# A change to a kernel

A Trainium2 kernel in Tile for eight cores. Each change is traced through the code before it is run; then its result is given, and at the end why.

## The inputs

From the reference program:

~~~python
kernel_name = 'mk_adaln_d1_jaxref_r4_151434'
_drawn_inputs = setup_float32
def setup_float32(seed: int=0):
    np.random.seed(seed)
    _w = jnp.asarray
    def _L0_attn_setup():
        import jax, jax.numpy as jnp
        import numpy as np
        import math
        B, S, DIM, HEADS = (2, 512, 256, 16)
        def _alibi_slopes(n_heads):
            def pow2_slopes(n):
                start = 2 ** (-2 ** (-(math.log2(n) - 3)))
                return [start * start ** i for i in range(n)]
            if math.log2(n_heads).is_integer():
                slopes = pow2_slopes(n_heads)
            else:
                closest = 2 ** math.floor(math.log2(n_heads))
                slopes = pow2_slopes(closest)
                slopes += pow2_slopes(2 * closest)[0::2][:n_heads - closest]
            return np.asarray(slopes, dtype=np.float32).reshape(n_heads, 1, 1)
        key = jax.random.key(0)
        k1, k2, k3 = jax.random.split(key, 3)
        x = jax.random.normal(k1, (B, S, DIM), dtype=jnp.float32)
        W_qkv = jax.random.normal(k2, (3 * DIM, DIM), dtype=jnp.float32) * 0.02
        W_o = jax.random.normal(k3, (DIM, DIM), dtype=jnp.float32) * 0.02
        return {'x': x, 'W_qkv': W_qkv, 'W_o': W_o}
    _L0_attn_in = _L0_attn_setup()
    def _L0_ffn_setup():
        import jax, jax.numpy as jnp
        import numpy as np
        D_MODEL = 256
        D_HIDDEN = 1024
        N_EXPERTS = 8
        B, S = (2, 512)
        key = jax.random.key(0)
        ks = jax.random.split(key, 4)
        sd = 1.0 / np.sqrt(D_MODEL)
        sh = 1.0 / np.sqrt(D_HIDDEN)
        return {'x': jax.random.normal(ks[0], (B, S, D_MODEL), dtype=jnp.float32), 'Wg': jax.random.normal(ks[1], (D_MODEL, N_EXPERTS), dtype=jnp.float32) * sd, 'bg': jnp.zeros((N_EXPERTS,), dtype=jnp.float32), 'W1': jax.random.normal(ks[2], (N_EXPERTS, D_MODEL, D_HIDDEN), dtype=jnp.float32) * sd, 'b1': jnp.zeros((N_EXPERTS, D_HIDDEN), dtype=jnp.float32), 'W2': jax.random.normal(ks[3], (N_EXPERTS, D_HIDDEN, D_MODEL), dtype=jnp.float32) * sh, 'b2': jnp.zeros((N_EXPERTS, D_MODEL), dtype=jnp.float32)}
    _L0_ffn_in = _L0_ffn_setup()
    _L0_c = _w((lambda *s: np.random.randn(*s).astype(np.float32) * 0.05)(2, 256))
    _L0_wmod = _w((lambda *s: np.random.randn(*s).astype(np.float32) * 0.05)(256, 6 * 256) * 256 ** (-0.5))
    _d = {'L0_attn_x': _L0_attn_in['x'], 'L0_attn_W_qkv': _L0_attn_in['W_qkv'], 'L0_attn_W_o': _L0_attn_in['W_o'], 'L0_ffn_Wg': _L0_ffn_in['Wg'], 'L0_ffn_bg': _L0_ffn_in['bg'], 'L0_ffn_W1': _L0_ffn_in['W1'], 'L0_ffn_b1': _L0_ffn_in['b1'], 'L0_ffn_W2': _L0_ffn_in['W2'], 'L0_ffn_b2': _L0_ffn_in['b2'], 'L0_c': _L0_c, 'L0_wmod': _L0_wmod}
    _x0 = _d['L0_attn_x']
    _d['L0_attn_x'] = jax.random.normal(jax.random.fold_in(jax.random.key(0), 1), (2, 2048, 256), dtype=_x0.dtype)
    del _x0
    return _d
def setup_float32(seed=0):
    import zlib
    import numpy as np
    out = dict(_drawn_inputs(seed))
    spreads = {'L0_ffn_bg': (0.0, 0.1), 'L0_ffn_b1': (0.0, 0.465), 'L0_ffn_b2': (0.0, 0.321)}
    factors = {'L0_attn_W_qkv': 3.097, 'L0_attn_W_o': 3.676}
    for name, (base, spread) in spreads.items():
        noise = np.random.default_rng([zlib.crc32(name.encode()), seed]).standard_normal(out[name].shape)
        drawn = base * np.exp(spread * noise) if base else spread * noise
        out[name] = jnp.asarray(drawn.astype(out[name].dtype))
    for name, factor in factors.items():
        out[name] = (out[name] * factor).astype(out[name].dtype)
    return out
def setup_inputs():
    return {k: jnp.asarray(v).astype(jnp.bfloat16) for k, v in setup_float32(0).items()}
~~~

## The kernel

This version passes the check below. Parts that the changes do not touch are left out, as marked.

~~~python
import numpy as np
import ml_dtypes
import concourse.bass as bass
from concourse import mybir
BF = mybir.dt.bfloat16
F32 = mybir.dt.float32
AF = mybir.ActivationFunctionType
OP = mybir.AluOpType
AX = mybir.AxisListType
ET = mybir.EngineType
NPBF = ml_dtypes.bfloat16
B, S, D, H, HD = 2, 2048, 256, 16, 16
E, HID = 8, 1024
# ... lines 14 to 27 stand in the diff
        for j in grp:
            if j < nb:
                unit.append((j, o, 512 - 32 * j))
                o += 512 - 32 * j
        if unit:
            units.append(unit)
    return units
def rounds_of(t):
    banks = [(t, g, u) for g in range(4) for u in head_units(NB[4 * t + g])]
    banks.sort(key=lambda z: (z[2][0][0], z[1]))
    return [banks[i:i + 2] for i in range(0, len(banks), 2)]
def consts(nc):
    c = {}
    c["ident"] = np.eye(128, dtype=np.float32)
    c["tri"] = np.triu(np.ones((128, 128), np.float32))
    c["ones"] = np.ones((128, 128), np.float32)
    c["iota"] = np.tile(np.arange(128, dtype=np.float32), (128, 1))
    c["ramp"] = np.tile(np.arange(8, 0, -1, dtype=np.float32), (128, 4))
    pos = np.arange(S, dtype=np.float64)
    bias = np.zeros((4, 4, 2, S), np.float32)
    for t in range(4):
        for g in range(4):
            v = (-np.float32(SLOPES[4 * t + g]) * pos).astype(np.float32)
            hi = v.astype(NPBF).astype(np.float32)
# ... lines 52 to 59 stand in the diff
        o += c[n].shape[1]
    big = np.concatenate([c[n] for n in order], 1).astype(NPBF)
    p = np.arange(128)[None, :]
    i = np.arange(128)[:, None] % 32
    mask = np.stack([np.where(p > 4 * i + r, -30000.0, 0.0) for r in range(4)]).astype(np.float32)
    colv = np.zeros((128, 1), np.float32)
# ... lines 66 to 73 stand in the diff
    x, Wqkv, Wo = ins["L0_attn_x"], ins["L0_attn_W_qkv"], ins["L0_attn_W_o"]
# ... lines 75 to 81 stand in the diff
            return wp.tile(shape, dt, name=name, tag=tag or name)
        def big():
            return ps.tile([128, 2, 512], F32, name="S", tag="S", bufs=3)
        def bigb():
            return ps.tile([128, 2, 512], BF, name="Sb", tag="S", bufs=3)
        def small():
            return ps.tile([128, 512], F32, name="O", tag="O", bufs=1)
        def accum():
            return ps.tile([128, 512], F32, name="A", tag="A", bufs=1)
        pid = nc.sync.partition_id()
        r = pid % 4
        cT = sb([128, 2], BF, "cT")
        cbig = sb([128, cbig_d.shape[1]], BF, "cbig")
        cf = sb([128, cf_d.shape[1]], F32, "cf")
        maskt = sb([128, 128], BF, "maskt")
        xq = sb([128, 4, D], BF, "xq")
        xk = [sb([128, 4, D], BF, f"xk{c}") for c in range(4)]
        wqn = sb([128, 6, D], BF, "wqn")
        wm = sb([128, 2, 6 * D], BF, "wm")
        won = sb([128, 2, D], BF, "won")
        w1 = sb([128, E, 2, HID], BF, "w1")
        w2 = sb([128, E, 8, D], BF, "w2")
        wg = sb([128, 2, E], BF, "wg")
        bgr = sb([1, E], BF, "bgr")
        b1n = sb([64, 128], BF, "b1n")
        b2b = sb([128, E, D], BF, "b2b")
        KT = [sb([128, S], BF, f"KT{t}") for t in range(4)]
        KW = [128 * max(NB[4 * t:4 * t + 4]) for t in range(4)]
        for t in range(4):
            (nc.vector if t < 2 else nc.gpsimd).memset(KT[t][:, 0:KW[t]], 0.0)
        xv = x[0].rearrange("(t p r) d -> p t r d", r=4, p=128)
        xkv = x[0].rearrange("(t p) d -> p t d", p=128)
        nc.scalar.dma_start(out=xk[0][:], in_=xkv[:, 0:4, :])
        nc.scalar.dma_start(out=cT[:], in_=cc_[0].rearrange("(k p) -> p k", p=128), allow_slow_non_contiguous=True)
        nc.scalar.dma_start(out=cbig[:, 0:160], in_=cbig_d[:, 0:160])
        nc.sync.dma_start(out=xq[:].unsqueeze(2), in_=xv[:, :, bass.ds(r, 1), :])
        nc.scalar.dma_start(out=wm[:, :, 0:512], in_=wmod.rearrange("(k p) n -> p k n", p=128)[:, :, 0:512])
        nc.scalar.dma_start(out=cf[:], in_=cf_d[:, :])
        nc.sync.dma_start(out=wqn[:], in_=Wqkv.rearrange("(b p) d -> p b d", p=128))
        nc.sync.dma_start(out=cbig[:, 160:], in_=cbig_d[:, 160:])
        for t in range(2):
            for g in range(4):
                nc.sync.dma_start(out=KT[t][32 * g + 16:32 * g + 18, 0:KW[t]], in_=cbias_d[t, g, :, 0:KW[t]])
        nc.sync.dma_start(out=maskt[:].unsqueeze(1), in_=cmask_d.rearrange("m p i -> p m i")[:, bass.ds(r, 1), :])
        for c in range(1, 4):
            nc.sync.dma_start(out=xk[c][:], in_=xkv[:, 4 * c:4 * c + 4, :])
        nc.sync.dma_start(out=wm[:, :, 512:], in_=wmod.rearrange("(k p) n -> p k n", p=128)[:, :, 512:])
        for t in range(2, 4):
            for g in range(4):
                nc.sync.dma_start(out=KT[t][32 * g + 16:32 * g + 18, 0:KW[t]], in_=cbias_d[t, g, :, 0:KW[t]])
        nc.sync.dma_start(out=won[:], in_=Wo.rearrange("(b p) d -> p b d", p=128))
        nc.sync.dma_start(out=wg[:], in_=Wg.rearrange("(k p) e -> p k e", p=128))
        nc.sync.dma_start(out=bgr[:], in_=bg[:].unsqueeze(0))
        nc.sync.dma_start(out=b1n[:], in_=b1.rearrange("e (c p) -> (e c) p", p=128))
        nc.sync.dma_start(out=b2b[:], in_=b2[:, :].unsqueeze(0).to_broadcast([128, E, D]))
        for e in range(E):
            nc.sync.dma_start(out=w1[:, e], in_=W1[e].rearrange("(k p) h -> p k h", p=128))
            nc.sync.dma_start(out=w2[:, e], in_=W2[e].rearrange("(c p) d -> p c d", p=128))
        def cst(n):
            o, w = offs[n]
            return cbig[:, o:o + w]
        ident, tri, ones, iota = cst("ident"), cst("tri"), cst("ones"), cst("iota")
        ramp = cst("ramp").rearrange("p (t e) -> p t e", e=E)
        eye32 = cst("eye32")
        identf, colv = cf[:, 0:128], cf[:, 128:129]
        wqkT = sb([128, 2, 8, 128], BF, "wqkT")
        wvT = sb([128, 2, D], BF, "wvT")
        negh = sb([128, 8], F32, "negh")
        hTq = sb([128, 2, 512], BF, "hTq")
        hTa = sb([128, 4, 2, 512], BF, "hTa")
        hT = [hTa[:, c] for c in range(4)]
        QT = [sb([128, 512], BF, f"QT{t}") for t in range(4)]
        Va = sb([128, 4, 4, H, 32], BF, "Va")
        V = [Va[:, c] for c in range(4)]
        OnT = sb([128, 4, 512], BF, "OnT")
# ... lines 157 to 162 left out
        sbT, cbT = modT[:, 6:8], modT[:, 8:10]
        gb = sb([128, D], F32, "gb")
        spb = sb([128, 2, 3, 128], BF, "spb")
        wop = sb([128, 2, 4, 4, 32], BF, "wop")
        woT = sb([128, 4, D], BF, "woT")
        wgf = sb([128, 2, E], F32, "wgf")
        wgm = sb([128, 2, E], F32, "wgm")
# ... lines 170 to 172 left out
        lgb = sb([128, E], F32, "lgb")
        b1T = sb([128, 64], F32, "b1T")
        def mod_cols(lo, hi):
            pm = small()
            for n in range(lo, hi):
# ... lines 178 to 180 left out
            nc.vector.tensor_reduce(modT[:, lo:hi], pm[:, 3 * lo:3 * hi].rearrange("p (n t) -> p n t", t=3), AX.X, OP.add)
        def gate(dst, src, shape, nm):
            sg = tp.tile(shape, F32, name="sg" + nm, bufs=1)
            nc.vector.tensor_scalar(sg[:], src, 0.0, 2.0, OP.is_ge, OP.mult)
            ab = tp.tile(shape, F32, name="ab" + nm, bufs=1)
            cp = tp.tile(shape, F32, name="cp" + nm, bufs=1)
            nc.vector.tensor_copy(cp[:], src)
            nc.vector.scalar_tensor_tensor(ab[:], cp[:], -1.0, cp[:], OP.mult, OP.max)
            nc.vector.tensor_scalar(ab[:], ab[:], 0.25, None, OP.max)
            nc.vector.scalar_tensor_tensor(dst, sg[:], -1.0, ab[:], OP.add, OP.mult)
        def ln_stats(src, nt, nm):
            st = tp.tile([128, nt, 6], F32, name="st" + nm)
            mv = tp.tile([128, nt, 2], F32, name="mv" + nm)
            for t in range(nt):
                nc.vector.bn_stats(st[:, t, :], src[:, t, :])
            for t in range(nt):
                nc.vector.bn_aggr(mv[:, t, :], st[:, t, :])
            return mv, nt, nm
        def ln_rs(mv, nt, nm):
            ve = tp.tile([128, nt], F32, name="ve" + nm)
            nc.vector.tensor_scalar(ve[:], mv[:, :, 1], EPS, None, OP.add)
            rs = tp.tile([128, nt], F32, name="rs" + nm)
            nc.gpsimd.tensor_tensor(rs[:], ve[:], negh[:, 0:nt], OP.pow)
            return mv, rs, nt, nm
        def ln_nb(mv, rs, nt, nm):
            nb_ = tp.tile([128, nt], F32, name="nb" + nm)
            nc.vector.scalar_tensor_tensor(nb_[:], mv[:, :, 0], -1.0, rs[:], OP.mult, OP.mult)
            return rs, nb_
        def ln_fin(*a):
            return ln_nb(*ln_rs(*a))
        def ln_norm(src, rs, nb_, engs):
            xn = tp.tile([128, 4, D], BF, name="xn", bufs=3)
            for t in range(4):
                engs[t].tensor_scalar(xn[:, t, :], src[:, t, :], rs[:, t:t + 1], nb_[:, t:t + 1], OP.mult, OP.add)
            return xn
        def ln_T(xn, dst, pts=None):
            if pts is None:
                pt = ps.tile([128, 2, 512], BF, name="pt", tag="O", bufs=1)
                halves = [pt[:, 0, :], pt[:, 1, :]]
            else:
                halves = [p[:] for p in pts]
            for dh in range(2):
                for t in range(4):
                    nc.tensor.transpose(halves[dh][:, 128 * t:128 * t + 128], xn[:, t, 128 * dh:128 * dh + 128], ident)
            for dh in range(2):
                if pts is not None and dh == 0:
                    nc.scalar.activation(dst[:, dh, :], halves[dh], AF.Identity, bias=modT[:, dh:dh + 1], scale=modT[:, 2 + dh:3 + dh])
                else:
                    nc.vector.tensor_scalar(dst[:, dh, :], halves[dh], modT[:, 2 + dh:3 + dh], modT[:, dh:dh + 1], OP.mult, OP.add)
        def q_proj(t, pq=None, act=False):
            pq = pq or small()[:]
            for dh in range(2):
                nc.tensor.matmul(pq, wqkT[:, dh, t, :], hTq[:, dh, :], start=(dh == 0), stop=(dh == 1))
            if act:
# ... lines 235 to 242 stand in the diff
            for dh in range(2):
                nc.tensor.matmul(pk[:, 0:w], wqkT[:, dh, 4 + t, :], hT[c][:, dh, 0:w], start=(dh == 0), stop=(dh == 1))
            cs = slice(512 * c, 512 * c + w)
            nc.vector.tensor_tensor(KT[t][:, cs], pk[:, 0:w], KT[t][:, cs], OP.add)
        def v_proj(c, half):
            pv = small()
            for uu in range(2):
                u = 2 * half + uu
                for dh in range(2):
                    nc.tensor.matmul(pv[:, 256 * uu:256 * uu + 256], hT[c][:, dh, 128 * u:128 * u + 128],
                                     wvT[:, dh, :], start=(dh == 0), stop=(dh == 1))
            nc.vector.tensor_copy(V[c][:, 2 * half:2 * half + 2, :, 0:16].rearrange("p u h c -> p (u h) c"),
                                  pv[:].rearrange("p (h c) -> p h c", c=16))
# ... lines 256 to 266 stand in the diff
                        nc.tensor.matmul(sp[:, a, o:o + w], KT[t][32 * g:32 * g + 32, 128 * j:128 * j + 128],
                                         QT[t][32 * g:32 * g + 32, 32 * j:512], start=True, stop=False)
                for a, (t, g, u) in enumerate(rd):
                    if i < len(u):
                        o = u[i][1]
                        nc.tensor.matmul(sp[:, a, o:o + 32], maskt[32 * g:32 * g + 32, :], eye32[32 * g:32 * g + 32, :],
                                         start=False, stop=True)
            P_[n] = P = pp.tile([128, 2, 512], BF, name="P")
            fill = [u[-1][1] + u[-1][2] for _, _, u in rd]
            if len(rd) == 2 and fill[0] == fill[1]:
                nc.scalar.activation(P[:, :, 0:fill[0]], sp[:, :, 0:fill[0]], AF.Exp)
            else:
                for a, f in enumerate(fill):
# ... lines 280 to 286 stand in the diff
                            todo.append((n, a, t, g, u[i]))
            todo.sort(key=lambda z: z[2])
            for n, a, t, g, (j, o, w) in todo:
                if t not in acc_:
                    acc_[t] = accum()
                seen[t, g] += 1
                left[t] -= 1
# ... lines 294 to 318 stand in the diff
            for n in range(2):
                nc.vector.tensor_scalar(wop[:, n, :, :, 0:16].rearrange("p t g c -> p (t g) c"),
                                        won[:, n, :].rearrange("p (h c) -> p h c", c=16), gaT[:, n:n + 1], None, OP.mult)
        def prep_wo(half):
            pwo = ps.tile([128, 512], BF, name="pwo", tag="O", bufs=1)
            for tt in range(2):
                for n in range(2):
                    nc.tensor.transpose(pwo[:, 256 * tt + 128 * n:256 * tt + 128 * n + 128],
                                        wop[:, n, 2 * half + tt].rearrange("p g c -> p (g c)"), ident)
            nc.vector.tensor_copy(woT[:, 2 * half:2 * half + 2].rearrange("p t n -> p (t n)"), pwo[:])
        def prep_b():
            mod_cols(6, 10)
            nc.vector.tensor_scalar(modT[:, 8:10], modT[:, 8:10], 1.0, None, OP.add)
            nc.vector.tensor_copy(wgf[:], wg[:])
            for k in range(2):
                nc.vector.tensor_scalar(wgm[:, k, :], wgf[:, k, :], cbT[:, k:k + 1], None, OP.mult)
            nc.vector.tensor_copy(sbB[:], sbT.unsqueeze(2).to_broadcast([128, 2, 128]))
            nc.vector.tensor_copy(bgf[:], bgr[:])
        def prep_lgb():
            plb = small()
            for k in range(2):
                nc.tensor.matmul(plb[:, 0:E], sbB[:, k, :], wgf[:, k, :], start=(k == 0), stop=False)
            nc.tensor.matmul(plb[:, 0:E], onesf[:], bgf[:], start=False, stop=True)
            nc.vector.tensor_copy(lgb[:], plb[:, 0:E])
        def prep_b1():
            pb1 = ps.tile([128, 64], BF, name="pb1", tag="O", bufs=1)
            nc.tensor.transpose(pb1[:], b1n[:], ident[0:64, 0:64])
            nc.vector.tensor_copy(b1T[:], pb1[:])
        def prep_gb():
            pgb = small()
# ... lines 349 to 351 left out
            gate(gb[:], pgb[:, 0:256], [128, D], "b")
        xn, st_ = {}, {}
        def task_T(c):
            return lambda: ln_T(xn[c], hT[c])
        def task_k(t, c):
            return lambda: k_proj(t, c)
        def task_v(c):
            return lambda: (v_proj(c, 0), v_proj(c, 1))
        def task_s(c):
            def run():
                mv = ln_stats(xk[c], 4, "k")
                xn[c] = ln_rs(*mv)
            return run
        def task_sh(c, half):
            def run():
                if half == 0:
                    st_[c] = (tp.tile([128, 4, 6], F32, name="stk"), tp.tile([128, 4, 2], F32, name="mvk"))
                st, mv = st_[c]
                for t in (2 * half, 2 * half + 1):
                    nc.vector.bn_stats(st[:, t, :], xk[c][:, t, :])
                for t in (2 * half, 2 * half + 1):
                    nc.vector.bn_aggr(mv[:, t, :], st[:, t, :])
                if half:
                    xn[c] = ln_rs(mv, 4, "k")
            return run
        def task_n(c):
            def run():
                mv, rs, _, _ = xn[c]
# ... lines 380 to 397 left out
        with tc.manual_schedule(engines={ET.PE, ET.Activation, ET.DVE, ET.Pool}):
# ... lines 399 to 413 left out
            nc.gpsimd.memset(wqkT[:], 0.0)
            for c in range(2):
                nc.gpsimd.memset(V[c][:, :, :, 16:32], 1.0)
            nc.vector.memset(onesf[:], 1.0)
            pwarm = small()
            def warmup(n):
                for _ in range(n):
                    nc.tensor.matmul(pwarm[:], warm[:, 0:128], warm[:], start=True, stop=True)
            def bank(tag):
                return ps.tile([128, 512], BF, name="pb" + tag, tag=tag, bufs=3 if tag == "S" else 1)
            def bankf():
                return ps.tile([128, 512], F32, name="pfS", tag="S", bufs=3)
            warmup(12)
            ln0 = ln_rs(*ln_stats(xk[0], 4, "k"))
            lnq = ln_rs(*ln_stats(xq, 4, "k"))
            pw = bigb()
            for n in range(4):
                for dh in range(2):
                    nc.tensor.transpose(pw[:, dh, 128 * n:128 * n + 128], wqn[:, n, 128 * dh:128 * dh + 128], ident)
            nc.scalar.copy(wqkT[:].rearrange("p h t (g c) -> p h (t g) c", c=32)[:, :, :, 0:16],
                           pw[:].rearrange("p h (x c) -> p h x c", c=16))
            pw2 = bigb()
            for n in range(2):
                for dh in range(2):
                    nc.tensor.transpose(pw2[:, dh, 128 * n:128 * n + 128], wqn[:, 4 + n, 128 * dh:128 * dh + 128], ident)
# ... lines 439 to 443 left out
            xn[0] = ln_norm(xk[0], *ln_nb(*ln0), [nc.vector] * 4)
            nc.vector.tensor_reduce(modT[:, 0:4], pm0[:, 0:12].rearrange("p (n t) -> p n t", t=3), AX.X, OP.add)
            nc.vector.tensor_scalar(modT[:, 2:4], modT[:, 2:4], 1.0, None, OP.add)
            warmup(4)
            ln_T(xn[0], hT[0], [bank("S"), bank("O")])
            nc.scalar.copy(wvT[:], pw2[:, :, 0:256])
            xnq = ln_norm(xq, *ln_nb(*lnq), [nc.vector, nc.vector, nc.gpsimd, nc.vector])
            k_proj(0, 0, bankf()[:])
            ln_T(xnq, hTq, [bank("A"), bank("S")])
            q_proj(0, bankf()[:], True)
            k_proj(1, 0)
            q_proj(1, accum()[:], True)
            qk(0)
            qk(1)
            xn[1] = ln_rs(*ln_stats(xk[1], 4, "k"))
            v_proj(0, 0)
            task_n(1)()
            v_proj(0, 1)
            for c in range(2, 4):
                nc.gpsimd.memset(V[c][:, :, :, 16:32], 1.0)
            nc.gpsimd.memset(wop[:], 0.0)
            nc.gpsimd.tensor_copy(spb[:], sparts[:].unsqueeze(3).to_broadcast([128, 2, 3, 128]))
            N = len(rounds)
            for m in range(0, N + 1, 2):
                for n in (m + 2, m + 3):
                    if n < N:
                        qk(n)
                pv([n for n in (m - 1, m) if 0 <= n < N])
                if m // 2 < len(steps):
                    for f in steps[m // 2]:
                        f()
                if norms and m // 2 >= 13:
                    norms.pop(0)()
            for f in norms:
                f()
        flips = [0]
        def flip(shape=(128, 512), dt=F32):
            flips[0] ^= 1
# ... lines 482 to 552 stand in the diff
            gl = tp.tile([128, 8, CAP], BF, name="gl", bufs=2)
            nc.scalar.activation(gl[:], hb[:], AF.Gelu)
            py = flip()
# ... lines 556 to 567 stand in the diff
        with tc.collective(replica_groups=[list(range(8))], shared_outs=[every[:]], sems=1) as col:
            (recv,) = col.sems
            inc = col.remote_dma_broadcast_einops(every[:], fin[:], remote_sem=recv, repeat="R p t d -> S p R t d")
            col.wait_inc(recv, inc, acquire=[every[:]])
        for b_ in range(2):
            ov = out[b_].rearrange("(t p r) d -> p t r d", p=128, r=4)
            for rr in range(4):
                nc.sync.dma_start(out=ov[:, :, rr, :], in_=every[:, 4 * b_ + rr])
~~~

## The check

Each version is built for the chip and then run in the instruction-level simulator with its race detector on. The run must end, and the outputs must be finite and agree with the reference within bounds. A version can fail by a data race, a semaphore race, a deadlock, NaN or inf, wrong values, a read of memory that it has not written, or a refusal by the build. The simulator fills memory that was never written with NaN and refuses most reads of bytes that still belong to an earlier tile. Tile gives a tile its slot at its first write; tiles of one tag take their slots in the order in which the code first writes them, while other ready work may be reordered; a deadlock over slots is found when the kernel is built.

## Change 1, to the kernel above

~~~diff
--- before.py
+++ after.py
@@ -14,14 +14,14 @@
 CAP = 128
 EPS = 1e-5
 SLOPES = [2.0 ** (-0.5 * (h + 1)) for h in range(H)]
-NB = [1, 1, 2, 2, 3, 4, 6, 8, 12, 16, 16, 16, 16, 16, 16, 16]
+NB = [1, 1, 2, 2, 3, 4, 6, 8, 16, 16, 16, 16, 16, 16, 16, 16]
 def input_shard_spec():
     return {
         "L0_attn_x": ("core_a", None, None),
         "L0_c": ("core_a", None),
     }
 def head_units(nb):
-    groups = [(j,) for j in range(8)] + [(8, 9), (10, 11, 12), (13, 14, 15)]
+    groups = [(j,) for j in range(8)] + [(8, 9), (10, 11), (12, 13, 14, 15)]
     units = []
     for grp in groups:
         unit, o = [], 0
@@ -52,8 +52,9 @@
             lo = (v - hi).astype(NPBF).astype(np.float32)
             for part, val in enumerate((hi, lo)):
                 bias[t, g, part] = val
+    c["blk"] = np.array([[float(p // 32 == g and p % 32 < 16) for g in range(4)] for p in range(128)], np.float32)
     c["eye32"] = np.tile(np.eye(32, dtype=np.float32), (4, 1))
-    order = ["ident", "eye32", "tri", "ones", "iota", "ramp"]
+    order = ["ident", "eye32", "tri", "ones", "iota", "ramp", "blk"]
     offs, o = {}, 0
     for n in order:
         offs[n] = (o, c[n].shape[1])
@@ -66,8 +67,18 @@
     for g in range(4):
         colv[32 * g + 16] = 1.0
         colv[32 * g + 17] = 1.0
-    f = np.concatenate([np.eye(128, dtype=np.float32), colv, np.full((128, 8), -0.5, np.float32)], 1)
-    return (nc.inline_tensor(big, "cbig"), offs, nc.inline_tensor(bias.astype(NPBF), "cbias"),
+    pos = np.arange(128)
+    mk = np.array([[float(j >= NB[h]) for h in range(8)] for j in range(16)], np.float32).reshape(1, 128).repeat(128, 0)
+    mq = np.stack([np.stack([(128 * u + pos >= 32 * NB[h]) for h in range(8)], 1) for u in range(4)], 1)
+    mq = mq.astype(np.float32).reshape(128, 32)
+    lim = np.zeros((128, 16), np.float32)
+    for h in range(8):
+        lim[:, h] = -SLOPES[h] * 128 * NB[h] - np.log1p(-np.exp(-SLOPES[h])) + np.log(2.0 ** 14) + 0.5
+    lim[:, 8:12] = [1e25, -1e-34, CAP - 0.5, 1.0]
+    f = np.concatenate([np.eye(128, dtype=np.float32), colv, lim, mk, mq], 1)
+    k = np.arange(512)[None, :]
+    maskx = np.stack([np.where(k > 4 * pos[:, None] + r, -1e30, 0.0) for r in range(4)]).astype(np.float32)
+    return (nc.inline_tensor(maskx.astype(NPBF), "cmaskx"), nc.inline_tensor(big, "cbig"), offs, nc.inline_tensor(bias.astype(NPBF), "cbias"),
             nc.inline_tensor(mask.astype(NPBF), "cmask"), nc.inline_tensor(f, "cf32"))
 def kernel(tc, ins, outs):
     nc = tc.nc
@@ -75,7 +86,7 @@
     Wg, bg, W1, b1 = ins["L0_ffn_Wg"], ins["L0_ffn_bg"], ins["L0_ffn_W1"], ins["L0_ffn_b1"]
     W2, b2, cc_, wmod = ins["L0_ffn_W2"], ins["L0_ffn_b2"], ins["L0_c"], ins["L0_wmod"]
     out = outs[0]
-    cbig_d, offs, cbias_d, cmask_d, cf_d = consts(nc)
+    maskx_d, cbig_d, offs, cbias_d, cmask_d, cf_d = consts(nc)
     with tc.sbuf_pool(name="w", bufs=1) as wp, tc.sbuf_pool(name="tmp", bufs=3) as tp, \
             tc.sbuf_pool(name="pp", bufs=6) as pp, tc.psum_pool(name="ps", bufs=1) as ps:
         def sb(shape, dt, name, tag=None):
@@ -235,8 +246,8 @@
                 nc.scalar.activation(QT[t][:], pq, AF.Identity, bias=colv, scale=HD ** -0.5)
             else:
                 nc.vector.tensor_scalar(QT[t][:], pq, HD ** -0.5, colv, OP.mult, OP.add)
-        def k_proj(t, c, pk=None):
-            w = min(512, KW[t] - 512 * c)
+        def k_proj(t, c, pk=None, full=False):
+            w = 512 if full else min(512, KW[t] - 512 * c)
             if w <= 0:
                 return
             pk = pk or small()[:]
@@ -256,11 +267,13 @@
         rounds = [rd for t in range(4) for rd in rounds_of(t)]
         S_, P_, acc_, den_, norms = {}, {}, {}, {}, []
         left = {t: sum(NB[4 * t:4 * t + 4]) for t in range(4)}
+        leftq = {q: 16 for q in range(4)}
+        rmax, rmin = sb([128, 4], F32, "rmax"), sb([128, 4], F32, "rmin")
         seen = {(t, g): 0 for t in range(4) for g in range(4)}
         def qk(n):
             rd = rounds[n]
             S_[n] = sp = big()
-            for i in range(3):
+            for i in range(4):
                 for a, (t, g, u) in enumerate(rd):
                     if i < len(u):
                         j, o, w = u[i]
@@ -280,7 +293,7 @@
                     nc.scalar.activation(P[:, a, 0:f], sp[:, a, 0:f], AF.Exp)
         def pv(ns):
             todo = []
-            for i in range(3):
+            for i in range(4):
                 for n in ns:
                     for a, (t, g, u) in enumerate(rounds[n]):
                         if i < len(u):
@@ -294,25 +307,28 @@
                 nc.tensor.matmul(acc_[t][32 * g:32 * g + 32, 32 * j:512], V[j // 4][:, j % 4, 4 * t + g, :],
                                  P_[n][:, a, o:o + w], start=(j == 0), stop=(seen[t, g] == NB[4 * t + g]),
                                  tile_position=(0, 32 * g), skip_group_check=True)
-                if left[t] == 0:
-                    acc = acc_[t]
-                    if t < 3:
-                        src = sb([128, 512], F32, f"accs{t}", f"xk{t}")
-                        nc.vector.tensor_copy(src[:], acc[:])
-                        norms.extend((lambda q=q, t=t, src=src: norm(t, src, q)) for q in range(4))
-                    else:
-                        for q in range(4):
-                            norm(t, acc, q)
+                if t == 3:
+                    leftq[j // 4] -= 1
+                    if leftq[j // 4] == 0:
+                        norm(3, acc_[3], j // 4)
+                elif left[t] == 0:
+                    src = sb([128, 512], F32, f"accs{t}", f"xk{t}")
+                    nc.vector.tensor_copy(src[:], acc_[t][:])
+                    norms.extend((lambda q=q, t=t, src=src: norm(t, src, q)) for q in range(4))
         def norm(t, src, q):
+            cs = slice(128 * q, 128 * q + 128)
             if q == 0:
                 den_[t] = tp.tile([128, 512], F32, name="den", bufs=1)
                 if t < 3:
                     nc.vector.stream_shuffle(den_[t][:], src[:], [16] * 32)
-            den, cs = den_[t], slice(128 * q, 128 * q + 128)
+            den = den_[t]
             if t == 3:
                 nc.vector.stream_shuffle(den[:, cs], src[:, cs], [16] * 32)
             nc.vector.reciprocal(den[:, cs], den[:, cs])
             (nc.gpsimd if t < 3 else nc.vector).tensor_tensor(OnT[:, t, cs], src[:, cs], den[:, cs], OP.mult)
+            if q == 3:
+                nc.vector.tensor_reduce(rmax[:, t:t + 1], den[:], AX.X, OP.max)
+                nc.vector.tensor_reduce(rmin[:, t:t + 1], den[:], AX.X, OP.min)
         def prep_ga():
             mod_cols(4, 6)
             gate(gaT[:], modT[:, 4:6], [128, 2], "a")
@@ -482,71 +498,137 @@
             n = "OA"[flips[0]]
             return ps.tile(list(shape), dt, name=n + "f", tag=n, bufs=1)
         x1 = sb([128, 4, D], F32, "x1")
-        for u in range(4):
+        xn2b = sb([128, 4, D], BF, "xn2b")
+        lg = sb([128, 4, E], F32, "lg")
+        mx = sb([128, 4], F32, "mx")
+        oh = sb([128, 4, E], F32, "oh")
+        ohb = sb([128, 4, E], BF, "ohb")
+        def out_proj(u, on):
             pa = flip()
             for t in range(4):
-                nc.tensor.matmul(pa[:, 0:D], OnT[:, t, 128 * u:128 * u + 128], woT[:, t, :], start=(t == 0), stop=(t == 3))
+                nc.tensor.matmul(pa[:, 0:D], on[:, t, 128 * u:128 * u + 128], woT[:, t, :], start=(t == 0), stop=(t == 3))
             nc.vector.tensor_tensor(x1[:, u, :], pa[:, 0:D], xq[:, u, :], OP.add)
-        rs2, nb2 = ln_fin(*ln_stats(x1, 4, "2"))
-        xn2 = sb([128, 4, D], F32, "xn2", "KT0")
-        xn2b = sb([128, 4, D], BF, "xn2b")
-        xnT = sb([128, 2, 512], F32, "xnT", "KT1")
-        pxt = big()
-        for u in range(4):
-            nc.vector.tensor_scalar(xn2[:, u, :], x1[:, u, :], rs2[:, u:u + 1], nb2[:, u:u + 1], OP.mult, OP.add)
-            nc.gpsimd.tensor_copy(xn2b[:, u, :], xn2[:, u, :])
+        def route(lo, hi, on):
+            for u in range(lo, hi):
+                out_proj(u, on)
+            n = hi - lo
+            rs2, nb2 = ln_fin(*ln_stats(x1[:, lo:hi, :], n, "2"))
+            plg = flip()
+            for u in range(lo, hi):
+                xn2 = tp.tile([128, D], F32, name="xn2", bufs=2)
+                nc.vector.tensor_scalar(xn2[:], x1[:, u, :], rs2[:, u - lo:u - lo + 1], nb2[:, u - lo:u - lo + 1], OP.mult, OP.add)
+                nc.gpsimd.tensor_copy(xn2b[:, u, :], xn2[:])
+                pxt = big()
+                for dh in range(2):
+                    nc.tensor.transpose(pxt[:, 0, 128 * dh:128 * dh + 128], xn2[:, 128 * dh:128 * dh + 128], identf)
+                xnT = tp.tile([128, 2, 128], F32, name="xnT", bufs=2)
+                nc.scalar.copy(xnT[:].rearrange("p a b -> p (a b)"), pxt[:, 0, 0:256])
+                for dh in range(2):
+                    nc.tensor.matmul(plg[:, E * u:E * u + E], xnT[:, dh, :], wgm[:, dh, :], start=(dh == 0), stop=(dh == 1))
+            sl = slice(lo, hi)
+            nc.vector.tensor_tensor(lg[:, sl], plg[:, E * lo:E * hi].rearrange("p (u e) -> p u e", e=E),
+                                    lgb[:].unsqueeze(1).to_broadcast([128, n, E]), OP.add)
+            nc.vector.tensor_reduce(mx[:, sl], lg[:, sl], AX.X, OP.max)
+            nc.vector.tensor_tensor(oh[:, sl], lg[:, sl], mx[:, sl].unsqueeze(2).to_broadcast([128, n, E]), OP.is_equal)
+            nc.vector.tensor_tensor(oh[:, sl], oh[:, sl], ramp[:, sl], OP.mult)
+            nc.vector.tensor_reduce(mx[:, sl], oh[:, sl], AX.X, OP.max)
+            nc.vector.tensor_tensor(ohb[:, sl], oh[:, sl], mx[:, sl].unsqueeze(2).to_broadcast([128, n, E]), OP.is_equal)
+        posm = sb([128, 4, E], F32, "posm")
+        Pd = [pp.tile([128, E, CAP], BF, name="Pd", tag="P") for u in range(4)]
+        PT = [sb([128, E, 128], BF, f"PT{u}", f"xk{u}") for u in range(4)]
+        def dispatch(lo, hi):
+            ppos = flip()
+            for u in range(lo, hi):
+                for v in range(u + 1):
+                    nc.tensor.matmul(ppos[:, E * u:E * u + E], tri if v == u else ones, ohb[:, v, :], start=(v == 0), stop=(v == u))
+            sl = slice(lo, hi)
+            nc.vector.tensor_tensor(posm[:, sl], ppos[:, E * lo:E * hi].rearrange("p (u e) -> p u e", e=E), ohb[:, sl], OP.mult)
+            nc.vector.tensor_scalar(posm[:, sl], posm[:, sl], -1.0, None, OP.add)
+            for u in range(lo, hi):
+                for e in range(E):
+                    nc.vector.tensor_scalar(Pd[u][:, e, :], iota, posm[:, u, e:e + 1], None, OP.is_equal)
+        def undispatch(u):
+            ppt = flip([128, E, 128], BF)
+            for e in range(E):
+                nc.tensor.transpose(ppt[:, e, :], Pd[u][:, e, :], ident)
+            nc.scalar.copy(PT[u][:], ppt[:])
+        route(0, 2, OnT)
+        dispatch(0, 2)
+        route(2, 4, OnT)
+        dispatch(2, 4)
+        xs = [sb([128, E * CAP], BF, "xs0", "hTq"), sb([128, E * CAP], BF, "xs1", "wqn")]
+        for half in range(2):
             for dh in range(2):
-                nc.tensor.transpose(pxt[:, dh, 128 * u:128 * u + 128], xn2[:, u, 128 * dh:128 * dh + 128], identf)
-        for dh in range(2):
-            nc.scalar.copy(xnT[:, dh, :], pxt[:, dh, :])
-        plg = small()
-        for u in range(4):
-            for dh in range(2):
-                nc.tensor.matmul(plg[:, E * u:E * u + E], xnT[:, dh, 128 * u:128 * u + 128], wgm[:, dh, :],
-                                 start=(dh == 0), stop=(dh == 1))
-        lg = sb([128, 4, E], F32, "lg")
-        nc.vector.tensor_tensor(lg[:], plg[:, 0:4 * E].rearrange("p (u e) -> p u e", e=E),
-                                lgb[:].unsqueeze(1).to_broadcast([128, 4, E]), OP.add)
-        mx = sb([128, 4], F32, "mx")
-        nc.vector.tensor_reduce(mx[:], lg[:], AX.X, OP.max)
-        oh = sb([128, 4, E], F32, "oh")
-        nc.vector.tensor_tensor(oh[:], lg[:], mx[:].unsqueeze(2).to_broadcast([128, 4, E]), OP.is_equal)
-        nc.vector.tensor_tensor(oh[:], oh[:], ramp, OP.mult)
-        nc.vector.tensor_reduce(mx[:], oh[:], AX.X, OP.max)
-        ohb = sb([128, 4, E], BF, "ohb")
-        nc.vector.tensor_tensor(ohb[:], oh[:], mx[:].unsqueeze(2).to_broadcast([128, 4, E]), OP.is_equal)
-        ppos = small()
-        for u in range(4):
-            for v in range(u + 1):
-                nc.tensor.matmul(ppos[:, E * u:E * u + E], tri if v == u else ones, ohb[:, v, :], start=(v == 0), stop=(v == u))
-        posm = sb([128, 4, E], F32, "posm")
-        nc.vector.tensor_tensor(posm[:], ppos[:, 0:4 * E].rearrange("p (u e) -> p u e", e=E), ohb[:], OP.mult)
-        nc.vector.tensor_scalar(posm[:], posm[:], -1.0, None, OP.add)
-        Pd = sb([128, 4, E, CAP], BF, "Pd", "Va")
-        for u in range(4):
-            for e in range(E):
-                nc.vector.tensor_scalar(Pd[:, u, e, :], iota, posm[:, u, e:e + 1], None, OP.is_equal)
-        xs = sb([128, 2, E * CAP], BF, "xs", "KT2")
-        for dh in range(2):
-            for half in range(2):
                 pd = flip()
                 for u in range(4):
                     nc.tensor.matmul(pd[:], xn2b[:, u, 128 * dh:128 * dh + 128],
-                                     Pd[:, u, 4 * half:4 * half + 4, :].rearrange("p e s -> p (e s)"), start=(u == 0), stop=(u == 3))
-                nc.vector.tensor_scalar(xs[:, dh, 512 * half:512 * half + 512], pd[:], cbT[:, dh:dh + 1], sbT[:, dh:dh + 1], OP.mult, OP.add)
-        PT = sb([128, E, 4, 128], BF, "PT", "hTa")
-        for e in range(E):
-            ppt = flip([128, 4, 128], BF)
+                                     Pd[u][:, 4 * half:4 * half + 4, :].rearrange("p e s -> p (e s)"), start=(u == 0), stop=(u == 3))
+                nc.vector.tensor_scalar(xs[dh][:, 512 * half:512 * half + 512], pd[:], cbT[:, dh:dh + 1], sbT[:, dh:dh + 1], OP.mult, OP.add)
+        for u in range(4):
+            undispatch(u)
+        blk = cst("blk")
+        lim = cf[:, 129:145]
+        mkk, mqq = cf[:, 145:273], cf[:, 273:305]
+        nrm = big()
+        for t in range(2):
+            sqq = tp.tile([128, 512], BF, name="sq", bufs=2)
+            nc.scalar.activation(sqq[:], QT[t][:], AF.Square)
             for u in range(4):
-                nc.tensor.transpose(ppt[:, u, :], Pd[:, u, e, :], ident)
-            nc.vector.tensor_copy(PT[:, e], ppt[:])
-        ys = sb([128, E, D], BF, "ys", "KT3")
+                o = 8 * u + 4 * t
+                nc.tensor.matmul(nrm[:, 1, o:o + 4], sqq[:, 128 * u:128 * u + 128], blk, start=True, stop=True)
+            for c in range(4):
+                pk = flip()
+                for dh in range(2):
+                    nc.tensor.matmul(pk[:], wqkT[:, dh, 4 + t, :], hT[c][:, dh, :], start=(dh == 0), stop=(dh == 1))
+                sqk = tp.tile([128, 512], BF, name="sq", bufs=2)
+                nc.scalar.activation(sqk[:], pk[:], AF.Square)
+                for u in range(4):
+                    o = 8 * (4 * c + u) + 4 * t
+                    nc.tensor.matmul(nrm[:, 0, o:o + 4], sqk[:, 128 * u:128 * u + 128], blk, start=True, stop=True)
+        nm = sb([128, 160], F32, "nm")
+        nc.vector.tensor_tensor(nm[:, 0:128], nrm[:, 0, 0:128], mkk, OP.mult)
+        nc.vector.tensor_tensor(nm[:, 128:160], nrm[:, 1, 0:32], mqq, OP.mult)
+        n16 = sb([128, 16], F32, "n16")
+        nc.vector.tensor_reduce(n16[:, 0:8], nm[:, 0:128].rearrange("p (j h) -> p h j", h=8), AX.X, OP.max)
+        nc.vector.tensor_reduce(n16[:, 8:16], nm[:, 128:160].rearrange("p (u h) -> p h u", h=8), AX.X, OP.max)
+        st3 = sb([128, 3], F32, "st3")
+        nc.vector.tensor_reduce(st3[:, 0:1], rmax[:], AX.X, OP.max)
+        nc.vector.tensor_reduce(st3[:, 1:2], rmin[:], AX.X, OP.min)
+        nc.vector.tensor_scalar(st3[:, 1:2], st3[:, 1:2], -1.0, None, OP.mult)
+        nc.vector.tensor_reduce(st3[:, 2:3], posm[:].rearrange("p u e -> p (u e)"), AX.X, OP.max)
+        pck = big()
+        nc.tensor.matmul(pck[0:16, 0, 0:128], n16[:], identf, start=True, stop=True)
+        for i in range(3):
+            nc.tensor.matmul(pck[0:1, 1, 128 * i:128 * i + 128], st3[:, i:i + 1], identf, start=True, stop=True)
+        mx16 = sb([16, 1], F32, "mx16")
+        nc.vector.tensor_reduce(mx16[:], pck[0:16, 0, 0:128], AX.X, OP.max)
+        vals = sb([1, 4], F32, "vals")
+        nc.vector.tensor_reduce(vals[:, 0:3], pck[0:1, 1, 0:384].rearrange("p (i q) -> p i q", q=128), AX.X, OP.max)
+        pck2 = flip()
+        nc.tensor.matmul(pck2[0:1, 0:16], mx16[:], identf[0:16, 0:16], start=True, stop=True)
+        ub = sb([1, 24], F32, "ub")
+        nc.vector.tensor_copy(ub[:, 0:16], pck2[0:1, 0:16])
+        nc.vector.tensor_tensor(ub[:, 0:8], ub[:, 0:8], ub[:, 8:16], OP.mult)
+        half_ = sb([1, 8], F32, "half_")
+        nc.gpsimd.memset(half_[:], 0.5)
+        nc.gpsimd.tensor_tensor(ub[:, 16:24], ub[:, 0:8], half_[:], OP.pow)
+        nc.vector.tensor_tensor(ub[:, 16:24], ub[:, 16:24], lim[0:1, 0:8], OP.add)
+        gmax = sb([1, 2], F32, "gmax")
+        nc.vector.tensor_reduce(gmax[:, 0:1], ub[:, 16:24], AX.X, OP.max)
+        nc.vector.tensor_scalar(gmax[:, 0:1], gmax[:, 0:1], 80.0, None, OP.min)
+        nc.scalar.activation(gmax[:, 1:2], gmax[:, 0:1], AF.Exp)
+        nc.vector.tensor_tensor(vals[:, 3:4], gmax[:, 1:2], vals[:, 0:1], OP.mult)
+        nc.vector.tensor_tensor(vals[:], vals[:], lim[0:1, 8:12], OP.is_gt)
+        flag = sb([1, 1], mybir.dt.int32, "flag")
+        nc.vector.tensor_reduce(gmax[:, 0:1], vals[:], AX.X, OP.max)
+        nc.vector.tensor_copy(flag[:], gmax[:, 0:1])
+        ys = sb([128, E, D], BF, "ys", "OnT")
         for e in range(E):
             ph = big()
             for c in range(8):
                 for dh in range(2):
                     nc.tensor.matmul(ph[:, c // 4, 128 * (c % 4):128 * (c % 4) + 128], w1[:, e, dh, 128 * c:128 * c + 128],
-                                     xs[:, dh, CAP * e:CAP * e + CAP], start=(dh == 0), stop=(dh == 1))
+                                     xs[dh][:, CAP * e:CAP * e + CAP], start=(dh == 0), stop=(dh == 1))
             hb = tp.tile([128, 8, CAP], F32, name="hb", bufs=2)
             nc.vector.tensor_tensor(hb[:], ph[:].rearrange("p a (c s) -> p (a c) s", s=CAP),
                                     b1T[:, 8 * e:8 * e + 8].unsqueeze(2).to_broadcast([128, 8, CAP]), OP.add)
@@ -556,12 +638,89 @@
             for c in range(8):
                 nc.tensor.matmul(py[:, 0:D], gl[:, c, :], w2[:, e, c, :], start=(c == 0), stop=(c == 7))
             nc.vector.tensor_tensor(ys[:, e, :], py[:, 0:D], b2b[:, e, :], OP.add)
-        fin = sb([128, 4, D], BF, "fin")
+        def exact():
+            mf = tp.tile([128, 512], BF, name="sq", bufs=2)
+            nc.sync.dma_start(out=mf[:].unsqueeze(1), in_=maskx_d.rearrange("m p i -> p m i")[:, bass.ds(r, 1), :])
+            for t in range(4):
+                nc.vector.memset(KT[t][:], 0.0)
+                for g in range(4):
+                    nc.sync.dma_start(out=KT[t][32 * g + 16:32 * g + 18, :], in_=cbias_d[t, g])
+                for c in range(4):
+                    k_proj(t, c, flip()[:], True)
+            onx = tp.tile([128, 4, 512], BF, name="onx", tag="hb", bufs=2)
+            for u in range(4):
+                ot = pp.tile([128, H, 32], BF, name="ot", tag="P")
+                for h in range(H):
+                    t, g = h // 4, h % 4
+                    banks = [big() for _ in range(u // 2 + 1)]
+                    mc = tp.tile([128, 4], F32, name="mc", bufs=2)
+                    for c in range(u + 1):
+                        nc.tensor.matmul(banks[c // 2][:, c % 2, :], QT[t][32 * g:32 * g + 32, 128 * u:128 * u + 128],
+                                         KT[t][32 * g:32 * g + 32, 512 * c:512 * c + 512], start=True, stop=True)
+                        if c < u:
+                            nc.vector.tensor_reduce(mc[:, c:c + 1], banks[c // 2][:, c % 2, :], AX.X, OP.max)
+                    sm = tp.tile([128, 512], F32, name="den", bufs=1)
+                    nc.vector.tensor_tensor(sm[:], banks[u // 2][:, u % 2, :], mf[:], OP.add)
+                    nc.vector.tensor_reduce(mc[:, u:u + 1], sm[:], AX.X, OP.max)
+                    ng = tp.tile([128, 1], F32, name="ng", bufs=2)
+                    nc.vector.tensor_reduce(ng[:], mc[:, 0:u + 1], AX.X, OP.max)
+                    nc.vector.tensor_scalar(ng[:], ng[:], -1.0, None, OP.mult)
+                    po = ps.tile([128, 32], F32, name="po", tag="A", bufs=1)
+                    for c in range(u + 1):
+                        pe = pp.tile([128, 512], BF, name="pe", tag="P")
+                        nc.scalar.activation(pe[:], sm[:] if c == u else banks[c // 2][:, c % 2, :], AF.Exp, bias=ng[:])
+                        pt = ps.tile([128, 4, 128], BF, name="ptx", tag="O", bufs=1)
+                        for jj in range(4):
+                            nc.tensor.transpose(pt[:, jj, :], pe[:, 128 * jj:128 * jj + 128], ident)
+                        ptb = pp.tile([128, 4, 128], BF, name="ptb", tag="P")
+                        nc.vector.tensor_copy(ptb[:], pt[:])
+                        for jj in range(4):
+                            nc.tensor.matmul(po[:], ptb[:, jj, :], V[c][:, jj, h, :], start=(c + jj == 0), stop=(c == u and jj == 3))
+                    rd = tp.tile([128, 1], F32, name="rd", bufs=2)
+                    nc.vector.reciprocal(rd[:], po[:, 16:17])
+                    nc.vector.tensor_scalar(ot[:, h, :], po[:], rd[:], None, OP.mult)
+                for t in range(4):
+                    pt = ps.tile([128, 4, 128], BF, name="ptx", tag="O", bufs=1)
+                    nc.tensor.transpose(pt[:, 0, :], ot[:, 4 * t:4 * t + 4, :].rearrange("p g c -> p (g c)"), ident)
+                    nc.vector.tensor_copy(onx[:, t, 128 * u:128 * u + 128], pt[:, 0, :])
+            route(0, 4, onx)
+            hx = pp.tile([128, 2, 512], BF, name="hx", tag="P")
+            for dh in range(2):
+                pt = ps.tile([128, 4, 128], BF, name="ptx", tag="O", bufs=1)
+                for u in range(4):
+                    nc.tensor.transpose(pt[:, u, :], xn2b[:, u, 128 * dh:128 * dh + 128], ident)
+                nc.vector.tensor_scalar(hx[:, dh, :], pt[:].rearrange("p u q -> p (u q)"), cbT[:, dh:dh + 1], sbT[:, dh:dh + 1], OP.mult, OP.add)
+            nc.vector.tensor_copy(oh[:], ohb[:])
+            acc = tp.tile([128, 4, D], F32, name="accx", tag="hb", bufs=2)
+            nc.vector.memset(acc[:], 0.0)
+            for e in range(E):
+                gx = sb([128, 8, 512], BF, "gx", "hTa")
+                for c in range(8):
+                    ph = flip()
+                    for dh in range(2):
+                        nc.tensor.matmul(ph[:], w1[:, e, dh, 128 * c:128 * c + 128], hx[:, dh, :], start=(dh == 0), stop=(dh == 1))
+                    nc.scalar.activation(gx[:, c, :], ph[:], AF.Gelu, bias=b1T[:, 8 * e + c:8 * e + c + 1])
+                for u in range(4):
+                    py = flip()
+                    for c in range(8):
+                        nc.tensor.matmul(py[:, 0:D], gx[:, c, 128 * u:128 * u + 128], w2[:, e, c, :], start=(c == 0), stop=(c == 7))
+                    yb = tp.tile([128, D], F32, name="yt", bufs=2)
+                    nc.vector.tensor_tensor(yb[:], py[:, 0:D], b2b[:, e, :], OP.add)
+                    nc.vector.scalar_tensor_tensor(acc[:, u, :], yb[:], oh[:, u, e:e + 1], acc[:, u, :], OP.mult, OP.add)
+            for u in range(4):
+                nc.vector.tensor_tensor(acc[:, u, :], acc[:, u, :], gb[:], OP.mult)
+                nc.vector.tensor_tensor(x1[:, u, :], x1[:, u, :], acc[:, u, :], OP.add)
+                nc.vector.memset(PT[u][:], 0.0)
+            nc.vector.memset(ys[:], 0.0)
+        unsafe = nc.values_load(flag[0:1, 0:1], min_val=0, max_val=1)
+        with tc.If(unsafe > 0):
+            exact()
+        fin = sb([128, 4, D], BF, "fin", "KT0")
         for u in range(4):
             pc = flip()
             for e in range(E):
-                nc.tensor.matmul(pc[:, 0:D], PT[:, e, u, :], ys[:, e, :], start=(e == 0), stop=(e == E - 1))
-            yt = tp.tile([128, D], F32, name="yt")
+                nc.tensor.matmul(pc[:, 0:D], PT[u][:, e, :], ys[:, e, :], start=(e == 0), stop=(e == E - 1))
+            yt = tp.tile([128, D], F32, name="yt", bufs=2)
             nc.vector.tensor_tensor(yt[:], pc[:, 0:D], gb[:], OP.mult)
             nc.vector.tensor_tensor(fin[:, u, :], yt[:], x1[:, u, :], OP.add)
         every = sb([128, 8, 4, D], BF, "every", "w1")
~~~

### Trace

1. The diff, hunk by hunk.
   - `NB[8]` goes from 12 to 16, and the tail groups become (10,11) and (12,13,14,15).
   - `cbig` gains `blk` (4 columns). `cf` loses 8 columns of -0.5 and gains `lim`, `mk` and `mq`. There is a new DRAM constant `cmaskx`.
   - `k_proj` gains `full`. `qk` and `pv` loop i to 4. New counters `leftq` and tiles `rmax`, `rmin`.
   - In `pv`, t = 3 calls `norm` per quarter, in the middle of accumulation. `norm` adds two reductions at q = 3 (SBUF tag "den").
   - The tail is rewritten: `route`, `dispatch`, `undispatch`. `Pd` moves to tag "P", `PT` to "xk0".."xk3", `xs` to "hTq" and "wqn", `ys` to "OnT".
   - A norm bound and a flag are computed (PSUM "S", "O", "A"). `exact()` stands under `tc.If`. `fin` moves to tag "KT0".

2. Units. For nb = 16 there are eight singles, then (8,9), (10,11) and (12..15): 11 units. Widths are 256+224 = 480, 192+160 = 352, and 128+96+64+32 = 320, all at most 512 columns, so each unit stays in one bank. The last unit has four members, and `for i in range(4)` covers them in both `qk` and `pv`. `KW[2]` was already 2048 through heads 9 to 11, so the keys and V blocks exist as before.

3. Number of rounds.
   - t = 0: NB 1,1,2,2 gives 6 banks, 3 rounds (0..2).
   - t = 1: NB 3,4,6,8 gives 21 banks, 11 rounds (3..13).
   - t = 2: 44 banks, 22 rounds (14..35).
   - t = 3: 44 banks, 22 rounds (36..57). N = 58.
   The old t = 2 had 10 + 33 = 43 banks, also 22 rounds, so the pacing of `steps` against m is unchanged.

4. Are the columns that `norm(3, acc_[3], q)` reads final at that moment? Quarter q holds columns 128q to 128q+127, and block j writes columns 32j to 511, so blocks j < 4q+4 contribute. `banks.sort(key=lambda z: (z[2][0][0], z[1]))` puts each single j in two rounds: j = 0 in 36 and 37, j = 3 in 42 and 43, j = 7 in 50 and 51. `leftq[0]` counts 4 heads times 4 blocks = 16 and reaches 0 at the second bank of round 43. Later matmuls start at column 128 or beyond, so the values are final.

5. Does the early read collide with the PE on the bank of tag "A"? The PSUM page of the Trainium skill says a TensorE write and a VectorE read of one bank and quadrant at once are an error, but that a synchronised read in the middle of a group is allowed. Tile serialises two engines within one tensor's bank, and `acc_[3]` is one tile. The matmuls after the read wait for it, so ordering here costs time only.

6. The early call also moves the first write of `den_[3]`. The line is `den_[t] = tp.tile([128, 512], F32, name="den", bufs=1)`. All four t share tag "den", which has one slot. When is `den_[2]` finished? Its users are the four lambdas that `norms.extend(...)` appends at the end of t = 2, popped by `if norms and m // 2 >= 13: norms.pop(0)()`, one per trip of the m loop, after `pv`.

7. The pops by hand, with `pv([m-1, m])`.
   - t = 0 ends in round 2, so its four are appended at m = 2.
   - t = 1 ends in round 13: appended at m = 14.
   - t = 2 ends in round 35: appended at m = 36.
   - Popping starts at m = 26: m = 26, 28, 30, 32 take t = 0.
   - m = 34, 36, 38, 40 take t = 1. At m = 36 the append comes in `pv`, behind the remaining t = 1 entries.
   - m = 42 takes `norm(2, src, 0)`, m = 44 q = 1, m = 46 q = 2, m = 48 q = 3.

8. The t = 3 calls. Quarter 0 is complete in round 43. `pv([43, 44])` runs at m = 44, and `todo` handles round 43 at i = 0 first, so `norm(3, acc_[3], 0)` is issued inside that `pv`, before the pop of m = 44. At that point only `norm(2, src, 0)` has been issued. `den_[2]` was first written at m = 42 by `nc.vector.stream_shuffle(den_[t][:], src[:], [16] * 32)`. Its columns 128 to 511 are still to be inverted and multiplied at m = 44, 46 and 48, and q = 3 also reduces the whole of it.

9. What does the Vector queue contain, then? In order:
   - m = 42: shuffle into `den_[2]`, reciprocal of columns 0 to 127;
   - m = 44, in `pv`: `nc.vector.stream_shuffle(den[:, cs], src[:, cs], [16] * 32)`, the first write of `den_[3]`;
   - m = 44, after `pv`: `nc.vector.reciprocal(den[:, cs], den[:, cs])` for t = 2, q = 1; later q = 2 and q = 3 and the two reductions.
   The first write of `den_[3]` needs the only slot, which is released after the last accessor of `den_[2]`. That accessor stands behind it on the same queue.

10. Can the scheduler move the t = 2 work ahead? The block stands under `with tc.manual_schedule(engines={ET.PE, ET.Activation, ET.DVE, ET.Pool})`, which names DVE, so the Vector instructions keep the written order. The ScalarE and VectorE queues are strict FIFO by the PSUM page of the Trainium skill. No other slot exists, and `bufs=1` is on the only line that makes this tile. The shuffle thus waits for instructions that can only come after it: a cycle.

11. Did the removed lines avoid this? They called `norm(t, acc, q)` for t = 3 only at `left[t] == 0`, that is at round 57, m = 58, ten after the last t = 2 pop at m = 48. The early call is what crosses the two lifetimes. Lines 380 to 397, which fill `steps`, are left out; the printed pops are the only visible ones.

12. Remaining places, briefly. The PSUM tags stay at 3×2 + 1 + 1 = 8 banks. In the bound code `nrm` holds one "S" slot while `flip` alternates "O" and "A", and `pck` takes a second slot. `plg` stays live across `route`'s loop, but no `flip` occurs inside that loop.

13. Tag sizes: `PT[u]` 2 KiB in "xk", `xs` 2 KiB in "hTq" and in the 3 KiB "wqn", `ys` 4 KiB in "OnT", `gx` 8 KiB in "hTa", `fin` 2 KiB in the 4 KiB "KT0", `Pd` 2 KiB in "P". `hTa` is last read by `k_proj` in `exact()`, before `gx` is written. `OnT` is last read by `route(2, 4, OnT)`, before `ys`. These close.

14. `cf` columns 129 to 136 formerly held -0.5 and now hold `lim`. The filling of `negh` is in a left-out part, so whether it read those columns cannot be decided; it has no weight here.

15. Weighing. The crossing on tag "den" follows from counts that do not depend on timing: the first write of `den_[3]` at m = 44, the last use of `den_[2]` at m = 48, one slot, a fixed Vector order. A slot deadlock is found when the kernel is built, so it is met before any value is computed. The forecast is a deadlock, reported by the build.

Verdict before the run: it deadlocks (chance of passing: 5 in 100).

### Result

The version deadlocked.

~~~text
concourse.bass_interp.DeadlockException: Deadlock detected!
Tile every_6035 (needed by I-6037, InstRemoteDMABroadcastHostgenTriggerAnt from kernel.py::727) is waiting for a slot of tag 'w1' of pool 'w' (bufs=1); all of that tag's slots are held by w1_120.
Tile Af_1344 (needed by I-1345, InstMatmult from kernel.py::509) is waiting for a slot of tag 'A' of pool 'ps' (bufs=1); all of that tag's slots are held by A_987.
Tile den_1102 (needed by I-1103, InstStreamShuffle from kernel.py::326) is waiting for a slot of tag 'den' (without tag= or offset=, a tile's tag is its name) of pool 'tmp' (bufs=1); all of that tag's slots are held by den_1082.
If the tiles on a line above must be live at the same time, raise bufs= for their tag or give some of them another tag.
Core 0, ins I-1104, InstReciprocal from kernel.py::327 deadlocked waiting for instruction I-1103, InstStreamShuffle from kernel.py::326 to complete in instruction I-1104
Core 0, ins I-1105, InstTensorTensor from kernel.py::328 deadlocked waiting for instruction I-1104, InstReciprocal from kernel.py::327 to complete in instruction I-1105
Core 0, ins I-1105, InstTensorTensor from kernel.py::328 deadlocked waiting for instruction I-1103, InstStreamShuffle from kernel.py::326 to start in instruction I-1105
Core 0, ins I-1106, InstMatmult from kernel.py::307 deadlocked waiting for instruction I-1105, InstTensorTensor from kernel.py::328 to complete in instruction I-1106
Core 0, ins I-1107, InstMatmult from kernel.py::307 deadlocked waiting for instruction I-1105, InstTensorTensor from kernel.py::328 to complete in instruction I-1107
Core 0, ins I-1107, InstMatmult from kernel.py::307 deadlocked waiting for instruction I-1106, InstMatmult from kernel.py::307 to start in instruction I-1107
Core 0, ins I-1109, InstMatmult from kernel.py::342 deadlocked waiting for instruction I-1107, InstMatmult from kernel.py::307 to start in instruction I-1109
[cut]
~~~

## Trying a fix

Steps 8 to 10 found it: `den_1102`, needed by shuffle I-1103 (line 326), waits for the slot of `den_1082`; I-1104 to I-1109 wait behind. A repair must give `den_[3]` separate storage. Tag "xk3" has 2 KiB, already free, and keeps the early quarters. The message is cut.

~~~diff
--- before.py
+++ after.py
@@ -319,5 +319,5 @@
             cs = slice(128 * q, 128 * q + 128)
             if q == 0:
-                den_[t] = tp.tile([128, 512], F32, name="den", bufs=1)
+                den_[t] = tp.tile([128, 512], F32, name="den", bufs=1) if t < 3 else sb([128, 512], F32, "den3", "xk3")
                 if t < 3:
                     nc.vector.stream_shuffle(den_[t][:], src[:], [16] * 32)
~~~

The first write of `den_[3]` no longer waits for `den_[2]`. Keys of blocks 12 to 15 for t = 2 need `xk[3]`, so its readers likely stand before m = 44; `PT[3]` is written after the last `norm`. Both tiles take 2 KiB, so space is unchanged. The risks are the rewritten tail, never reached so far, and a possible left-out reader of the removed -0.5 columns of `cf`. Chance of passing: 77 in 100.

The patched version deadlocked.

~~~text
concourse.bass_interp.DeadlockException: Deadlock detected!
Tile Af_5334 (needed by I-5335, InstMatmult from kernel.py::701) is waiting for a slot of tag 'A' of pool 'ps' (bufs=1); all of that tag's slots are held by Af_5326.
Tile gx_5325 (needed by I-5329, InstActivation from kernel.py::702) is waiting for a slot of tag 'hTa' of pool 'w' (bufs=1); all of that tag's slots are held by hTa_188.
Tile Of_5338 (needed by I-5339, InstMatmult from kernel.py::701) is waiting for a slot of tag 'O' of pool 'ps' (bufs=1); all of that tag's slots are held by Of_5330.
If the tiles on a line above must be live at the same time, raise bufs= for their tag or give some of them another tag.
Core 0, ins I-5336, InstMatmult from kernel.py::701 deadlocked waiting for instruction I-5335, InstMatmult from kernel.py::701 to start in instruction I-5336
[cut]
~~~

### A second try, on top of the first

The run shows that the "den" fault is gone and another that it hid now shows. `gx_5325` waits for tag "hTa", held by `hTa_188`; both `Af_5334` and `Of_5338` wait behind it, since the flips in front, `Af_5326` and `Of_5330`, await the Gelu into `gx`. The message is cut. `hTa` is made outside `tc.If` but last read inside, by `k_proj(t, c, flip()[:], True)`. The `If` is one unit to the scheduler, so the outer tile's slot is likely freed only behind it, while `gx` needs it within. The line `gx = sb(...)` of change 1 set this off; step 13 missed it. A repair that needs no slot handover avoids this. A view of `hTa` has the same 8 x 512 columns, and access dependencies order its reuse. No other printed tag crosses so: `fin` follows the `If`.

~~~diff
--- before.py
+++ after.py
@@ -695,5 +695,5 @@
             nc.vector.memset(acc[:], 0.0)
             for e in range(E):
-                gx = sb([128, 8, 512], BF, "gx", "hTa")
+                gx = hTa[:].rearrange("p c h q -> p (c h) q")
                 for c in range(8):
                     ph = flip()
~~~

No tile inside the `If` then waits for a slot whose holder is still used there. The first Gelu write waits only for the reads by `k_proj`, and each later expert for the matmuls of the one before; nothing behind the `If` reads `hTa`. Space is unchanged. What remains is untested: the values of the rewritten tail, the branch flag and the left-out readers of `cf`. Chance of passing: 77 in 100.

The patched version passed the check.

The run confirms both mends together; the patched version was not run on a chip. The first try's run showed the "den" wait gone; the second mend was tested only on top of the first. They cure both faults and keep the early quarters. "already free" for tag "xk3" leans on left-out `steps`. That a repair "must" give `den_[3]` separate storage says too much: issuing all four t = 2 calls of `norm` before the first t = 3 call would also keep the two lifetimes apart. The view spends no new storage; it gives up only `gx` as a tile of its own.

## Why change 1 failed

Two rules decide the case.

- "den": a new tile's first write waits until the last accessor of the slot's holder is done, by the text of the check and the message. Before the change, `norm` for t = 3 ran only at `left[t] == 0`, at m = 58, ten after the last t = 2 pop.
- "hTa": inside an `If`, a tile cannot take over a slot whose holder was first written outside and is still used inside. The first try's run bears this out: program order alone, with the last read of `hTa` in front of `gx`, did not free the slot. That the release stands behind the `If` is a likely reading, since the `If` is scheduled as one unit. A view needs no slot, and read and write dependencies order it. Before the change there was neither an `exact()` nor a `gx`, so nothing inside an `If` asked for this slot.

On a chip. The build stops while the instructions are being ordered, so no program exists and nothing reaches a chip.

The trace in hindsight. The forecast of a deadlock was right, and steps 7 to 10 decided it: their counts, the pops of t = 2 at m = 42 to 48 among them, hold.

Step 11 noted that lines 380 to 397 are unseen; its count needed only the printed pops. Step 10 looks only at the line that makes `den_[t]`; `sm` in `exact()` also takes the tag "den" with `bufs=1`, but it is written later and does not bear on the crossing. Step 14 left `negh` open; the patched version keeps `lim` in those `cf` columns and passes the check, which settles it for the simulator.

Step 13 closed `gx` on tag "hTa" by order of use alone. The first try's run deadlocked there, so that closing did not hold: the last read of `hTa` and the first write of `gx` both stand inside the `If`.

To carry over. When a change calls a routine earlier and that routine first-writes a tile of a `bufs=1` tag, list the loop trip of the previous tile's last accessor, deferred calls in a queue included, against the new first write. On an engine kept in written order, a first write placed ahead of that accessor, or ahead of work that the accessor needs, deadlocks the build. With more slots per tag, the same test applies to the tile whose slot the new one needs. Inside an `If`, check also that no new tile takes the slot of an outer tile still used there; a view of the outer tile avoids the handover.
